# A change to a kernel

A Trainium2 kernel in Tile for eight cores. Each change is traced through the code before it is run; then its result is given, and at the end why.

## The inputs

From the reference program:

~~~python
kernel_name = 'mk_prb_d2_jaxref_r8_6604c0'
~~~

The reference program's inputs, by name, type and shape, before any split over the cores:

~~~text
L0_attn_x: bfloat16 [16, 512, 128]
L0_attn_W: bfloat16 [128, 128]
L0_attn_k_norm_w: bfloat16 [8]
L0_attn_o_norm_w: bfloat16 [128]
L0_attn_o_norm_b: bfloat16 [128]
L0_attn_eta_raw: bfloat16 [16]
L0_attn_lam_logit: bfloat16 [16]
L0_ffn_w1_w: bfloat16 [512, 128]
L0_ffn_w1_s: bfloat16 [512]
L0_ffn_w2_w: bfloat16 [512, 128]
L0_ffn_w2_s: bfloat16 [512]
L0_ffn_h1_w: bfloat16 [512, 512]
L0_ffn_h1_s: bfloat16 [512]
L0_ffn_h2_w: bfloat16 [512, 512]
L0_ffn_h2_s: bfloat16 [512]
L0_ffn_w3_w: bfloat16 [128, 512]
L0_ffn_w3_s: bfloat16 [128]
L1_attn_Wq: bfloat16 [128, 128]
L1_attn_bq: bfloat16 [128]
L1_attn_Wk: bfloat16 [128, 128]
L1_attn_bk: bfloat16 [128]
L1_attn_Wv: bfloat16 [128, 128]
L1_attn_bv: bfloat16 [128]
L1_attn_Wo: bfloat16 [128, 128]
L1_attn_bo: bfloat16 [128]
L1_attn_gamma: bfloat16 [16]
L1_ffn_W: bfloat16 [128, 128]
L1_ffn_b: bfloat16 [128]
L1_ffn_V_r: bfloat16 [128, 32]
L1_ffn_C: bfloat16 [128, 32]
~~~

## The kernel

This version passes the check below. Parts that the changes do not touch are left out, as marked.

~~~python
import numpy as np
from concourse import mybir
dt = mybir.dt
A = mybir.AluOpType
F = mybir.ActivationFunctionType
X = mybir.AxisListType
BF = dt.bfloat16
FP = dt.float32
def input_shard_spec():
    return {"L0_attn_x": (("core_a", "core_b", "hbm"), None, None)}
def _tables():
    p = np.arange(128)
    c32 = np.arange(32)
    cols = {}
    parts = []
    off = 0
    def add(name, a):
        nonlocal off
        a = np.asarray(a, np.float32).reshape(128, -1)
        cols[name] = (off, off + a.shape[1])
        parts.append(a)
        off += a.shape[1]
# ... lines 23 to 52 left out
    add("ex", np.tile(np.concatenate([tri, np.arange(1, 17)])[None], (128, 1)))
# ... lines 54 to 59 left out
def kernel(tc, ins, outs):
# ... lines 61 to 64 left out
    NB = bf_np.shape[1]
    tab_bf = nc.inline_tensor(bf_np.astype(ml_dtypes.bfloat16), name="tab_bf")
    V, S, G, T = nc.vector, nc.scalar, nc.gpsimd, nc.tensor
    import contextlib
    with contextlib.ExitStack() as es:
        cp = es.enter_context(tc.sbuf_pool(name="cp", bufs=1))
        wk = es.enter_context(tc.sbuf_pool(name="wk", bufs=2))
        w1p = es.enter_context(tc.sbuf_pool(name="w1p", bufs=1))
        pa = es.enter_context(tc.psum_pool(name="pa", bufs=4))
        pc = es.enter_context(tc.psum_pool(name="pc", bufs=2))
        pt = es.enter_context(tc.psum_pool(name="pt", bufs=2))
        def pbig(name="big"):
            return pa.tile([128, 512], FP, name=name, tag="big")
        def ptr(name="tr"):
            return pt.tile([128, 1024], BF, name=name, tag="tr")
        def perm(ap):
            return ap.rearrange("p (g h d) -> p g d h", g=4, h=4, d=8)
        NOS = mybir.DependencyInfo(mybir.DependencyClass.NoSync, mybir.DependencyReason.DATA)
        def after(x, y_):
            tc.add_manual_dep(x.ins, y_.ins.name, NOS, reason="table phase")
        pre = S.preload_act_table_set("natural_log_exp_and_others")
        VA = cp.tile([32, 32], BF, name="VA")
        VR = cp.tile([32, 128], BF, name="VR")
        G.memset(VA[:], 0.0)
        G.memset(VR[:], 0.0)
        cb = cp.tile([128, NB], BF, name="cb")
        xB = cp.tile([128, 8, 128], BF, name="xB")
# ... lines 92 to 98 left out
        def wload(name, rows, ncol, eng):
            k = rows // 128
            t = cp.tile([128, k, ncol], BF, name="ld_" + name)
            eng.dma_start(out=t[:], in_=ins[name][:, :].rearrange("(k p) f -> p k f", p=128))
            return t
        nc.sync.dma_start(out=xB[:, 4:8], in_=xsrc[:, 4:8])
        W0 = wload("L0_attn_W", 128, 128, nc.sync)
        nc.sync.dma_start(out=cb[:, c1:NB], in_=tab_bf[:, c1:NB])
        w1 = wload("L0_ffn_w1_w", 512, 128, nc.sync)
        w2 = wload("L0_ffn_w2_w", 512, 128, nc.sync)
        VROW = {}
        r = 0
        for s, n in (("L0_ffn_w1_s", 4), ("L0_ffn_w2_s", 4), ("L0_ffn_h1_s", 4), ("L0_ffn_h2_s", 4), ("L0_ffn_w3_s", 1),
                     ("L0_attn_o_norm_w", 1), ("L0_attn_o_norm_b", 1), ("L1_attn_bq", 1), ("L1_attn_bk", 1),
                     ("L1_attn_bv", 1), ("L1_attn_bo", 1), ("L1_ffn_b", 1)):
            G.dma_start(out=VR[r:r + n, :], in_=ins[s][:].rearrange("(k p) -> k p", p=128))
            VROW[s] = r
            r += n
        h1 = wload("L0_ffn_h1_w", 512, 512, nc.sync)
        h2 = wload("L0_ffn_h2_w", 512, 512, nc.sync)
        w3 = wload("L0_ffn_w3_w", 128, 512, nc.sync)
        Wq = wload("L1_attn_Wq", 128, 128, nc.sync)
        Wk = wload("L1_attn_Wk", 128, 128, nc.sync)
        Wv = wload("L1_attn_Wv", 128, 128, nc.sync)
        Wo = wload("L1_attn_Wo", 128, 128, nc.sync)
        LW = wload("L1_ffn_W", 128, 128, nc.sync)
        LV = wload("L1_ffn_V_r", 128, 32, nc.sync)
        LC = wload("L1_ffn_C", 128, 32, nc.sync)
        def c(name):
            a, b = cols[name]
            return cb[:, a:b]
        ident = c("ident")
        hmask = c("hmask")
        epsc = cp.tile([128, 2], FP, name="epsc")
        G.memset(epsc[:, 0:1], 1e-5)
        G.memset(epsc[:, 1:2], float(np.finfo(np.float32).eps) * 1e-5)
        rm = cp.tile([128, 4], FP, name="rm")
        V.tensor_copy(rm[:], c("rm"))
        eo = cp.tile([128, 2], FP, name="eo")
        V.tensor_copy(eo[:], c("eo"))
        tpa = ptr("pa0")
        T.transpose(tpa[0:32, 0:32], VA[:], ident[0:32, 0:32])
        VAT = cp.tile([32, 4], BF, name="VAT")
        V.tensor_copy(VAT[:], tpa[0:32, 0:4])
        MM = cp.tile([32, 2, 4], BF, name="MM")
        V.tensor_tensor(MM[:], VAT[:, 0:2].unsqueeze(2).to_broadcast([32, 2, 4]),
                        c("rm")[0:32].unsqueeze(1).to_broadcast([32, 2, 4]), A.mult)
        ppv = pbig("ppv")
        T.matmul(ppv[:, 0:4], c("ind")[0:32, :], VAT[:], start=True, stop=True)
        T.matmul(ppv[:, 4:12], c("indg")[0:32, :], MM[:].rearrange("p a b -> p (a b)"), start=True, stop=True)
        pv = cp.tile([128, 12], FP, name="pv")
        V.tensor_copy(pv[:], ppv[:, 0:12])
        kwc = pv[:, 3:4]
        lg = cp.tile([128, 5], FP, name="lg")
        et = cp.tile([128, 5], FP, name="et")
        def small_params():
# ... lines 155 to 160 left out
            lp = cp.tile([128, 5], FP, name="lp")
            V.tensor_scalar(lp[:], lg[:], 1.0, None, A.add)
            ll = cp.tile([128, 5], FP, name="ll")
# ... lines 164 to 166 left out
            lnl = cp.tile([128, 5], FP, name="lnl")
# ... lines 168 to 171 left out
            bp = cp.tile([128, 5], FP, name="bp")
# ... lines 173 to 177 left out
        ext = cp.tile([128, 136, 4], FP, name="ext")
        dtri = cp.tile([128, 120, 4], BF, name="dtri")
        lamb = cp.tile([128, 16, 4], BF, name="lamb")
        dm = cp.tile([128, 2, 4], BF, name="dm")
        dmf = cp.tile([128, 4], FP, name="dmf")
        lam16 = cp.tile([128, 1], FP, name="lam16")
        DG = cp.tile([128, 32], BF, name="DG")
        i32rep = cp.tile([128, 16, 32], BF, name="i32rep")
        resetr = cp.tile([128, 256], BF, name="resetr")
        lng = cp.tile([128, 1], FP, name="lng")
        ramp = cp.tile([128, 512], FP, name="ramp")
        Gq = cp.tile([128, 512], BF, name="Gq")
        def decay_tables():
            G.tensor_tensor(ext[:], c("ex").unsqueeze(2).to_broadcast([128, 136, 4]),
                            lnlam4.unsqueeze(1).to_broadcast([128, 136, 4]), A.mult)
            S.activation(ext[:], ext[:], F.Exp)
            G.tensor_copy(lamb[:], ext[:, 120:136])
            V.tensor_tensor(dtri[:], ext[:, 0:120], bp4.unsqueeze(1).to_broadcast([128, 120, 4]), A.mult)
            m15 = cp.tile([128, 1], FP, name="m15")
            G.tensor_copy(m15[:], c("m15"))
            S.activation(dmf[:], lnlam4, F.Exp, scale=m15[:])
            V.tensor_tensor(dmf[:], dmf[:], bp4, A.mult)
            for i in range(2):
                V.tensor_scalar(dm[:, i], dmf[:], eo[:, i:i + 1], None, A.mult)
            S.activation(lam16[:], lnlam_p, F.Exp, scale=16.0)
            V.tensor_scalar(DG[:], c("i32"), lam16[:], None, A.mult)
            V.tensor_scalar(lng[:], pv[:, 2:3], 1e-30, None, A.max)
            S.activation(lng[:], lng[:], F.Ln)
            return S.activation(Gq[:], ramp[:], F.Exp, scale=lng[:])
        def const_tables():
            G.iota(ramp[:], pattern=[[1, 512]], base=0, channel_multiplier=0, allow_small_or_imprecise_dtypes=True)
            G.tensor_copy(i32rep[:], c("i32").unsqueeze(1).to_broadcast([128, 16, 32]))
            G.tensor_copy(resetr[:].rearrange("p (f n) -> p f n", n=8),
                          c("reset").unsqueeze(1).to_broadcast([128, 32, 8]))
        xT = cp.tile([128, 2, 512], BF, name="xT")
        xnT = cp.tile([128, 2, 512], BF, name="xnT")
        kT = cp.tile([128, 2, 512], BF, name="kT")
        fT = cp.tile([128, 2, 512], BF, name="fT")
        kG = cp.tile([128, 2, 16, 32], BF, name="kG")
        phase = {"ln": pre}
        def rstd(psum, eps_i, name):
            n = psum.shape[-1]
            r = wk.tile([128, n], FP, name=name + "l")
            i_ln = S.activation(r[:], psum, F.Ln, bias=epsc[:, eps_i:eps_i + 1])
            if phase["ln"] is not None:
                after(i_ln, phase["ln"])
            r2 = wk.tile([128, n], BF, name=name + "r")
            last = S.activation(r2[:], r[:], F.Exp, scale=-0.5)
            return r2, last
        def layernorm(src_bf, dst, nm, cen):
            n = src_bf.shape[-1]
            pp_ = pbig(nm + "c")
            ps = pp_[:, 0:n]
            T.matmul(ps, c(cen), src_bf, start=True, stop=True)
            sq = wk.tile([128, n], BF, name="sqh")
            S.activation(sq[:], ps, F.Square)
            pq_ = pbig(nm + "v")
            pv_ = pq_[:, 0:n]
            T.matmul(pv_, c("ones"), sq[:], start=True, stop=True)
            r, _ = rstd(pv_, 0, "lnh")
            V.tensor_tensor(dst, ps, r[:], A.mult)
        def front(b):
            tp = ptr("xtr")
            for k in range(4):
                T.transpose(tp[:, 128 * k:128 * k + 128], xB[:, 4 * b + k, :], ident)
            if b:
                S.activation(xT[:, b], tp[:, 0:512], F.Copy)
            else:
                V.tensor_copy(xT[:, b], tp[:, 0:512])
            ps = pbig("c0")
            T.matmul(ps[:], c("cen"), xT[:, b], start=True, stop=True)
            pcp = pbig("cP")
            T.matmul(pcp[:], c("cenP"), xT[:, b], start=True, stop=True)
            sq = wk.tile([128, 512], BF, name="sq")
            S.activation(sq[:], ps[:], F.Square)
            p2 = pbig("kss")
            T.matmul(p2[:], c("hm8"), sq[:], start=True, stop=False)
            T.matmul(p2[:], c("epsn"), sq[:], start=False, stop=True)
            pv_ = pbig("v0")
            T.matmul(pv_[:], c("ones"), sq[:], start=True, stop=True)
            rr, _ = rstd(p2[:], 1, "kr")
            V.scalar_tensor_tensor(kT[:, b], pcp[:], kwc, rr[:], A.mult, A.mult)
            r0, last = rstd(pv_[:], 0, "ln")
            V.tensor_tensor(xnT[:, b], ps[:], r0[:], A.mult)
            return last
        def front2(b):
            sq2 = wk.tile([128, 512], BF, name="sq")
            S.activation(sq2[:], kT[:, b], F.Square)
            p3 = pbig("kss2")
            T.matmul(p3[:], c("hm"), sq2[:], start=True, stop=True)
            S.activation(fT[:, b], p3[:], F.Identity, scale=bp_p, bias=1.0)
        def wtrans(dst_ap, blocks):
            n = len(blocks)
            for i0 in range(0, n, 8):
                bl = blocks[i0:i0 + 8]
                tp = ptr("wtr")
                for i, a in enumerate(bl):
                    T.transpose(tp[:, 128 * i:128 * i + 128], a, ident)
                S.activation(dst_ap[:, 128 * i0:128 * (i0 + len(bl))], tp[:, 0:128 * len(bl)], F.Copy)
        def wtrans_perm(dst, src, permcol=True):
            tp = ptr("wtr")
            T.transpose(tp[:, 0:128], src, ident)
            if permcol:
                V.tensor_copy(dst.rearrange("p (g d h) -> p g d h", g=4, d=8, h=4), perm(tp[:, 0:128]))
            else:
                V.tensor_copy(dst, tp[:, 0:128])
        WT = cp.tile([128, 128], BF, name="WT")
        wtrans_perm(WT[:], W0[:, 0, :])
        pvn = cp.tile([128, 32], FP, name="pvn")
        pvb = cp.tile([128, 32], BF, name="pvb")
        pvp = cp.tile([128, 2], FP, name="pvp")
        bias0 = cp.tile([128, 384], BF, name="bias0")
        one5 = cp.tile([32, 512], BF, name="one5")
        VOB = cp.tile([32, 128], BF, name="VOB")
        w12T = cp.tile([128, 1024], BF, name="w12T")
        h1T = cp.tile([128, 4, 512], BF, name="h1T")
        h2T = cp.tile([128, 4, 512], BF, name="h2T")
        w3T = cp.tile([128, 512], BF, name="w3T")
        w3s = cp.tile([128, 512], BF, name="w3s")
        def pcol(n, k=0):
            return pvn[:, VROW[n] + k:VROW[n] + k + 1]
        def vec_params():
            tpv = ptr("pvr")
            T.transpose(tpv[:, 0:32], VR[:], ident[0:32, 0:32])
            V.tensor_copy(pvn[:], tpv[:, 0:32])
            G.tensor_copy(pvb[:], pvn[:])
            pq2 = pbig("bqk")
            rb = VROW["L1_attn_bq"]
            T.matmul(pq2[:, 0:2], c("pmT"), pvb[:, rb:rb + 2], start=True, stop=True)
            V.tensor_copy(pvp[:], pq2[:, 0:2])
            pb = pbig("bias0")
            def sel(n):
                return ident[0:32, VROW[n]:VROW[n] + 1].to_broadcast([32, 128])
            b0kv = pb[:, 0:256].rearrange("p (g w f) -> p g w f", g=4, w=2)
            for i, n in enumerate(("L1_attn_bk", "L1_attn_bv")):
                for g in range(4):
                    T.matmul(b0kv[:, g, i], sel(n),
                             VR[:, 32 * g:32 * g + 32].rearrange("p (h d) -> p d h", h=4), start=True, stop=True)
            T.matmul(pb[:, 256:384], sel("L1_attn_bo"), VR[:], start=True, stop=False)
            T.matmul(pb[:, 256:384], sel("L1_ffn_b"), VR[:], start=False, stop=True)
            V.tensor_copy(bias0[:], pb[:, 0:384])
            G.memset(one5[:], 1.0)
            ro = VROW["L0_attn_o_norm_b"]
            rof = cp.tile([32, 1], FP, name="rof")
            G.tensor_copy(rof[:], ident[0:32, ro:ro + 1])
            G.tensor_scalar(VOB[:], VR[:], rof[:], None, A.mult)
        def ffn_weights():
            wtrans(w12T[:], [w1[:, k, :] for k in range(4)] + [w2[:, k, :] for k in range(4)])
            G.tensor_scalar(w3s[:], w3[:, 0, :], pcol("L0_ffn_w3_s"), None, A.mult)
        def ffn_weights2():
            for hT, h in ((h1T, h1), (h2T, h2)):
                for i in (0, 2):
                    wtrans(hT[:, i:i + 2].rearrange("p a b -> p (a b)"),
                           [h[:, o, 128 * (i + j):128 * (i + j) + 128] for j in range(2) for o in range(4)])
            wtrans(w3T[:], [w3s[:, 128 * k:128 * k + 128] for k in range(4)])
        Xt = cp.tile([128, 2, 16, 2, 32], BF, name="Xt")
        def solve(b):
            kg = wk.tile([128, 16, 32], BF, name="kg")
            V.transpose(kg[:], kT[:, b].rearrange("p (c t) -> p t c", t=16))
            tpk = ptr("kGt")
            for n in range(16):
                for g in range(4):
                    gs = slice(32 * g, 32 * g + 32)
                    T.transpose(tpk[gs, 32 * n:32 * n + 32], kT[gs, b, 32 * n:32 * n + 32], c("i32")[gs, :])
            ps = pbig("s")
            for t in range(16):
                for g in range(4):
                    T.matmul(ps[32 * g:32 * g + 32, 32 * t:32 * t + 32],
                             xnT[:, b].rearrange("p (c t) -> p t c", t=16)[:, t, :],
                             WT[:, 32 * g:32 * g + 32], start=True, stop=True)
            S.activation(Xt[:, b, :, 0, :], ps[:].rearrange("p (t f) -> p t f", t=16), F.Copy)
            S.activation(kG[:, b].rearrange("p a b -> p (a b)"), tpk[:, 0:512], F.Copy)
            G.tensor_tensor(Xt[:, b, :, 1, :].rearrange("p t (d h) -> p t d h", h=4),
                            kg[:].rearrange("p t (d h) -> p t d h", h=4),
                            lamb[:].unsqueeze(2).to_broadcast([128, 16, 8, 4]), A.mult)
            pr = w1p.tile([128, 120, 32], BF, name="pr")
            o = 0
            for j in range(15):
                n = 15 - j
                V.tensor_tensor(pr[:, o:o + n], kg[:, j + 1:16],
                                kg[:, j:j + 1].to_broadcast([128, n, 32]), A.mult)
                o += n
            t1 = w1p.tile([128, 120, 16], BF, name="t1")
            V.tensor_tensor(t1[:], pr[:, :, 0:16], pr[:, :, 16:32], A.add)
            t2 = w1p.tile([128, 120, 8], BF, name="t2")
            V.tensor_tensor(t2[:], t1[:, :, 0:8], t1[:, :, 8:16], A.add)
            t3 = wk.tile([128, 120, 4], BF, name="t3")
            V.tensor_tensor(t3[:], t2[:, :, 0:4], t2[:, :, 4:8], A.add)
            N = wk.tile([128, 120, 4], BF, name="N")
            V.tensor_tensor(N[:], t3[:], dtri[:], A.mult)
            o = 0
            for j in range(15):
                n = 15 - j
                tm = wk.tile([128, 15, 64], BF, name="tm")
                V.tensor_tensor(
                    tm[:, 0:n].rearrange("p n (q h) -> p n q h", h=4),
                    Xt[:, b, j].rearrange("p w (d h) -> p (w d) h", h=4).unsqueeze(1).to_broadcast([128, n, 16, 4]),
                    N[:, o:o + n].unsqueeze(2).to_broadcast([128, n, 16, 4]), A.mult)
                xs = Xt[:, b, j + 1:16].rearrange("p t w f -> p t (w f)")
                V.tensor_tensor(xs, xs, tm[:, 0:n], A.add)
                o += n
        nhf = cp.tile([128, 2, 4, 512], BF, name="nhf")
        def ffn_a(b, prev):
            hh = wk.tile([128, 4, 512], BF, name="hh")
            for k in range(4):
                p1 = pbig("w1")
                T.matmul(p1[:], w12T[:, 128 * k:128 * k + 128], xnT[:, b], start=True, stop=True)
                a = wk.tile([128, 512], BF, name="sil")
                i_s = S.activation(a[:], p1[:], F.Silu, scale=pcol("L0_ffn_w1_s", k))
                for q in prev:
                    after(i_s, q)
                p2 = pbig("w2")
                T.matmul(p2[:], w12T[:, 512 + 128 * k:512 + 128 * k + 128], xnT[:, b], start=True, stop=True)
                a2 = wk.tile([128, 512], BF, name="lin")
                S.activation(a2[:], p2[:], F.Identity, scale=pcol("L0_ffn_w2_s", k))
                G.tensor_tensor(hh[:, k], a[:], a2[:], A.mult)
            return hh, i_s
        def ffn_b(b, hh, prev):
            for li, hT in (("L0_ffn_h1_s", h1T), ("L0_ffn_h2_s", h2T)):
                nh = wk.tile([128, 4, 512], BF, name="nh") if hT is h1T else nhf[:, b]
                for k in range(4):
                    p1 = pbig("hl")
                    for i in range(4):
                        T.matmul(p1[:], hT[:, i, 128 * k:128 * k + 128], hh[:, i], start=(i == 0), stop=(i == 3))
                    i_g = S.activation(nh[:, k], p1[:], F.Gelu, scale=pcol(li, k))
                    for q in prev:
                        after(i_g, q)
                hh = nh
            return i_g
        WqT = cp.tile([128, 128], BF, name="WqT")
        WkT = cp.tile([128, 128], BF, name="WkT")
        WvT = cp.tile([128, 128], BF, name="WvT")
        WoT = cp.tile([128, 128], BF, name="WoT")
        kvT = cp.tile([128, 4, 64], BF, name="kvT")
        WoM = cp.tile([128, 4, 128], BF, name="WoM")
        VC = cp.tile([128, 2, 128], BF, name="VC")
        WeT = cp.tile([128, 128], BF, name="WeT")
        def l1_weights():
            wtrans_perm(WqT[:], Wq[:, 0, :])
            wtrans_perm(WkT[:], Wk[:, 0, :])
            wtrans_perm(WvT[:], Wv[:, 0, :])
            wtrans_perm(WoT[:], Wo[:, 0, :], permcol=False)
            pwo = pbig("wo")
            T.matmul(pwo[:, 0:128], c("pmT"), WoT[:], start=True, stop=True)
            G.tensor_copy(kvT[:, :, 0:32], WkT[:].rearrange("p (g f) -> p g f", g=4))
            G.tensor_copy(kvT[:, :, 32:64], WvT[:].rearrange("p (g f) -> p g f", g=4))
            for i in range(4):
                V.tensor_scalar(WoM[:, i], pwo[:, 0:128], rm[:, i:i + 1], None, A.mult)
            G.memset(VC[:], 0.0)
            tpv = ptr("wtr")
            T.transpose(tpv[0:32, 0:128], LV[:, 0, :], ident)
            T.transpose(tpv[0:32, 128:256], LC[:, 0, :], ident)
            V.tensor_copy(VC[0:32, 0], tpv[0:32, 0:128])
            V.tensor_copy(VC[0:32, 1], tpv[0:32, 128:256])
            pw = pbig("weff")
            T.matmul(pw[:, 0:128], VC[:, 0], VC[:, 1], start=True, stop=False)
            T.matmul(pw[:, 0:128], LW[:, 0, :], ident, start=False, stop=True)
            V.tensor_copy(WeT[:], pw[:, 0:128])
        y = cp.tile([128, 2, 4, 128], BF, name="y")
        def scan_prep(b):
            KT = wk.tile([128, 512], BF, name="KT")
            WTt = wk.tile([128, 512], BF, name="WTt")
            V.transpose(KT[:].rearrange("p (c t) -> p t c", t=16), Xt[:, b, :, 1, :])
            V.transpose(WTt[:].rearrange("p (c t) -> p t c", t=16), Xt[:, b, :, 0, :])
            KG = wk.tile([128, 16, 32], BF, name="KG")
            WG = wk.tile([128, 16, 32], BF, name="WG")
            tpg = ptr("KWt")
            for n in range(16):
                for g in range(4):
                    gs = slice(32 * g, 32 * g + 32)
                    T.transpose(tpg[gs, 32 * n:32 * n + 32], KT[gs, 32 * n:32 * n + 32], c("i32")[gs, :])
            S.activation(KG[:].rearrange("p a b -> p (a b)"), tpg[:, 0:512], F.Copy)
            for n in range(16):
                for g in range(4):
                    gs = slice(32 * g, 32 * g + 32)
                    T.transpose(tpg[gs, 512 + 32 * n:512 + 32 * n + 32], WTt[gs, 32 * n:32 * n + 32], c("i32")[gs, :])
            S.activation(WG[:].rearrange("p a b -> p (a b)"), tpg[:, 512:1024], F.Copy)
            kdm = wk.tile([128, 16, 2, 32], BF, name="kdm")
            for e in range(2):
                G.tensor_tensor(kdm[:, :, e].rearrange("p n (d h) -> p n d h", h=4),
                                kG[:, b].rearrange("p n (d h) -> p n d h", h=4),
                                dm[:, e].unsqueeze(1).unsqueeze(1).to_broadcast([128, 16, 8, 4]), A.mult)
            PT = wk.tile([128, 16, 2, 32], BF, name="PT")
            for hf in range(2):
                pp = pbig("P")
                for g in range(4):
                    gs = slice(32 * g, 32 * g + 32)
                    T.matmul(pp[gs, :], DG[gs, :], i32rep[gs].rearrange("p a b -> p (a b)"), start=True, stop=True)
                for n in range(8):
                    for g in range(4):
                        gs = slice(32 * g, 32 * g + 32)
                        T.matmul(pp[gs, 64 * n:64 * n + 64], KG[gs, 8 * hf + n],
                                 kdm[gs, 8 * hf + n].rearrange("p e f -> p (e f)"), start=False, stop=True,
                                 skip_group_check=True)
                V.tensor_tensor(PT[:, 8 * hf:8 * hf + 8].rearrange("p n e f -> p (n e) f"),
                                pp[:].rearrange("p (n f) -> p n f", f=32),
                                hmask.unsqueeze(1).to_broadcast([128, 16, 32]), A.mult)
            return KT, WTt, WG, kdm, PT
        def chain(b, KT, WTt, WG, kdm, PT):
            Sa = wk.tile([128, 33, 32], BF, name="Sa")
            G.memset(Sa[:, 0], 0.0)
            for ci in range(31):
                n, e = ci // 2, ci % 2
                pch = pc.tile([128, 32], FP, name="ch", tag="ch")
                for g in range(4):
                    gs = slice(32 * g, 32 * g + 32)
                    T.matmul(pch[gs, :], kdm[gs, n, e], WG[gs, n], start=True, stop=(ci == 0))
                if ci:
                    for g in range(4):
                        gs = slice(32 * g, 32 * g + 32)
                        T.matmul(pch[gs, :], PT[gs, n, e], Sa[gs, ci], start=False, stop=True)
                S.activation(Sa[:, ci + 1], pch[:], F.Copy)
            return KT, WTt, Sa
        x1s = [cp.tile([128, 512], BF, name=f"x1_{b}") for b in range(2)]
        xn2s = [cp.tile([128, 512], BF, name=f"xn2_{b}") for b in range(2)]
        Cz = cp.tile([128, 2, 32, 8], BF, name="Cz")
        G.memset(Cz[:], 0.0)
        lay = [dict(), dict()]
        def post(b, h, KT, WTt, Sa):
            x1, xn2 = x1s[b], xn2s[b]
            hs = slice(256 * h, 256 * h + 256)
            Sm = wk.tile([128, 16, 32], BF, name="Sm")
            for q in range(2):
                V.tensor_tensor(Sm[:, 8 * q:8 * q + 8], Sa[:, 16 * h + 8 * q:16 * h + 8 * q + 8],
                                hmask.unsqueeze(1).to_broadcast([128, 8, 32]), A.mult)
            pwt = pbig("w")
            for ci in range(16):
                for g in range(4):
                    gs = slice(32 * g, 32 * g + 32)
                    tk = 256 * h + 16 * ci
                    T.matmul(pwt[gs, 16 * ci:16 * ci + 16], Sm[gs, ci], KT[gs, tk:tk + 16], start=True, stop=True)
            w1_ = wk.tile([128, 256], BF, name="w1_")
            V.tensor_tensor(w1_[:], pwt[:, 0:256], WTt[:, hs], A.add)
            w2_ = wk.tile([128, 256], BF, name="w2_")
            V.tensor_tensor(w2_[:], w1_[:], fT[:, b, hs], A.mult)
            yt = wk.tile([128, 256], BF, name="yt")
            layernorm(w2_[:], yt[:], "lo", "cenPN")
            pw3 = pbig("w3")
            p3 = pw3[:, 0:256]
            T.matmul(p3, ident, xT[:, b, hs], start=True, stop=False)
            T.matmul(p3, VOB[:], one5[:, 0:256], start=False, stop=False)
            for i in range(4):
                T.matmul(p3, w3T[:, 128 * i:128 * i + 128], nhf[:, b, i, hs], start=False, stop=(i == 3))
            V.scalar_tensor_tensor(x1[:, hs], yt[:], pcol("L0_attn_o_norm_w"), p3, A.mult, A.add)
            layernorm(x1[:, hs], xn2[:, hs], "l1", "cen")
        def layer1(b, h):
            x1, xn2 = x1s[b], xn2s[b]
            hs = slice(256 * h, 256 * h + 256)
            xh = xn2[:, hs]
            pq = pbig("q")
            T.matmul(pq[:, 0:256], WqT[:], xh, start=True, stop=True)
            T.matmul(pq[:, 256:512], WkT[:], xh, start=True, stop=True)
            qG = wk.tile([128, 256], BF, name="qG")
            V.scalar_tensor_tensor(qG[:], pq[:, 0:256], pvp[:, 0:1], Gq[:, hs], A.add, A.mult)
            qm = wk.tile([128, 4, 256], BF, name="qm")
            for i in range(4):
                V.tensor_scalar(qm[:, i], qG[:], rm[:, i:i + 1], None, A.mult)
            k1 = wk.tile([128, 256], BF, name="k1")
            S.activation(k1[:], pq[:, 256:512], F.Identity, bias=pvp[:, 1:2])
            kv = wk.tile([128, 8, 64], BF, name="kv")
            pkv = pbig("kv")
            for g in range(4):
                gs = slice(32 * g, 32 * g + 32)
                T.matmul(pkv[gs, :].rearrange("p (n f) -> p n f", n=8), c("ones")[:, 0:32],
                         bias0[:, 64 * g:64 * g + 64].unsqueeze(1).to_broadcast([128, 8, 64]),
                         start=True, stop=True)
            for n in range(8):
                for g in range(4):
                    gs = slice(32 * g, 32 * g + 32)
                    tk = 256 * h + 32 * n
                    T.matmul(pkv[gs, 64 * n:64 * n + 64], xn2[:, tk:tk + 32], kvT[:, g],
                             start=False, stop=True, skip_group_check=True)
            S.activation(kv[:].rearrange("p n f -> p (n f)"), pkv[:], F.Copy)
            pd_ = pbig("dS")
            pd = pd_[:, 0:256]
            if h:
                Sp = lay[b]["S1"][:].rearrange("p (f n) -> p f n", n=8)
                G.tensor_copy(Cz[:, b, :, 0:1], Sp[:, :, 7:8])
                T.matmul(pd, ident, Cz[:, b].rearrange("p f n -> p (f n)"), start=True, stop=True)
            for n in range(8):
# ... lines 558 to 561 left out
            S1 = wk.tile([128, 256], BF, name="S1", bufs=4)
            V.tensor_tensor_scan(S1[:], resetr[:], pd, 0.0, A.mult, A.add)
            lay[b]["S1"] = S1
            sc = wk.tile([128, 8, 128], BF, name="sc")
            R = wk.tile([128, 4, 256], BF, name="R")
            def scores(q):
                psc = pbig("sc")
                for n in range(4):
                    for g in range(4):
                        gs = slice(32 * g, 32 * g + 32)
                        tk = 32 * (4 * q + n)
                        T.matmul(psc[gs, 128 * n:128 * n + 128], k1[gs, tk:tk + 32], qm[gs, :, tk:tk + 32],
                                 start=True, stop=True)
                V.tensor_tensor(sc[:, 4 * q:4 * q + 4].rearrange("p n (h i) -> p (n h) i", i=32),
                                psc[:].rearrange("p (n i) -> p n i", i=32),
                                c("causal").unsqueeze(1).to_broadcast([128, 16, 32]), A.mult)
            def readout(q):
                pr_ = pbig("R")
                for n in range(4):
                    for g in range(4):
                        gs = slice(32 * g, 32 * g + 32)
                        m = 4 * q + n
                        tk = 32 * m
                        o_ = pr_[gs, 128 * n:128 * n + 128]
                        first = m == 0 and h == 0
                        T.matmul(o_, kv[gs, m, 32:64], sc[gs, m], start=True, stop=first)
                        if not first:
                            st = S1[gs].rearrange("p (f n) -> p n f", n=8)[:, m - 1] if m else Sp[gs, :, 7]
                            T.matmul(o_, st, qm[gs, :, tk:tk + 32], start=False, stop=True)
                S.activation(R[:, :, 128 * q:128 * q + 128].rearrange("p h (n i) -> p n h i", i=32),
                             pr_[:].rearrange("p (n h i) -> p n h i", n=4, h=4), F.Copy)
            scores(0)
            scores(1)
            readout(0)
            readout(1)
            po_ = pbig("o")
            po = po_[:, 0:256]
            T.matmul(po.rearrange("p (k f) -> p k f", k=2), c("ones"),
                     bias0[:, 256:384].unsqueeze(1).to_broadcast([128, 2, 128]), start=True, stop=True)
            for k in range(2):
                o_ = po[:, 128 * k:128 * k + 128]
                T.matmul(o_, xn2[:, 256 * h + k:256 * h + 256:2], WeT[:], start=False, stop=True, skip_group_check=True)
                T.matmul(o_, x1[:, 256 * h + k:256 * h + 256:2], ident, start=False, stop=True, skip_group_check=True)
            for k in range(2):
                o_ = po[:, 128 * k:128 * k + 128]
                for i in range(4):
                    T.matmul(o_, R[:, i, k::2], WoM[:, i], start=False, stop=True, skip_group_check=True)
            S.activation(y[:, b, 2 * h:2 * h + 2].rearrange("p k f -> p (k f)"), po, F.Copy)
        const_tables()
        front(0)
        lf = front(1)
        decay_tables()
        solve(0)
        front2(0)
        front2(1)
        vec_params()
        ffn_weights()
        hh0, i0 = ffn_a(0, [lf])
        hh1, i1 = ffn_a(1, [lf])
        ffn_weights2()
        l1_weights()
        g0 = ffn_b(0, hh0, [i0, i1])
        g1 = ffn_b(1, hh1, [i0, i1])
        pre2 = S.preload_act_table_set("natural_log_exp_and_others")
        after(pre2, g0)
        after(pre2, g1)
        phase["ln"] = pre2
        p0 = scan_prep(0)
        ch0 = chain(0, *p0)
        solve(1)
        p1 = scan_prep(1)
        ch1 = chain(1, *p1)
        every = cp.tile([128, 4, 8, 256], BF, name="every")
        oo = out[:, :, :].flatten().rearrange("(r u p f) -> u p r f", r=8, u=4, p=128)
        with tc.collective(replica_groups=[list(range(8))], shared_outs=[every[:]], sems=4) as cc:
            for u in range(4):
                b, h = u // 2, u % 2
                post(b, h, *(ch0, ch1)[b])
                layer1(b, h)
                cc.remote_dma_broadcast_einops(every[:, u], y[:, b, 2 * h:2 * h + 2].rearrange("p k f -> p (k f)"),
                                               remote_sem=cc.sems[u], repeat="R p f -> S p R f")
            for u in range(4):
                cc.wait_inc(cc.sems[u], 16, acquire=[every[:, u]])
                nc.sync.dma_start(out=oo[u], in_=every[:, u])
~~~

## The check

Each version is built for the chip and then run in the instruction-level simulator with its race detector on. The run must end, and the outputs must be finite and agree with the reference within bounds. A version can fail by a data race, a semaphore race, a deadlock, NaN or inf, wrong values, a read of memory that it has not written, or a refusal by the build. The simulator fills memory that was never written with NaN and refuses most reads of bytes that still belong to an earlier tile. Tile gives a tile its slot at its first write; tiles of one tag take their slots in the order in which the code first writes them, while other ready work may be reordered; a deadlock over slots is found when the kernel is built.

## Change 1, to the kernel above

~~~diff
--- before.py
+++ after.py
@@ -70,13 +70,12 @@
         cp = es.enter_context(tc.sbuf_pool(name="cp", bufs=1))
         wk = es.enter_context(tc.sbuf_pool(name="wk", bufs=2))
         w1p = es.enter_context(tc.sbuf_pool(name="w1p", bufs=1))
-        pa = es.enter_context(tc.psum_pool(name="pa", bufs=4))
+        pa = es.enter_context(tc.psum_pool(name="pa", bufs=3))
         pc = es.enter_context(tc.psum_pool(name="pc", bufs=2))
-        pt = es.enter_context(tc.psum_pool(name="pt", bufs=2))
-        def pbig(name="big"):
-            return pa.tile([128, 512], FP, name=name, tag="big")
-        def ptr(name="tr"):
-            return pt.tile([128, 1024], BF, name=name, tag="tr")
+        def pbig(name="big", st="A"):
+            return pa.tile([128, 512], FP, name=name, tag="big" + st)
+        def ptr(name="tr", st="B"):
+            return pa.tile([128, 1024], BF, name=name, tag="big" + st)
         def perm(ap):
             return ap.rearrange("p (g h d) -> p g d h", g=4, h=4, d=8)
         NOS = mybir.DependencyInfo(mybir.DependencyClass.NoSync, mybir.DependencyReason.DATA)
@@ -111,7 +110,7 @@
         for s, n in (("L0_ffn_w1_s", 4), ("L0_ffn_w2_s", 4), ("L0_ffn_h1_s", 4), ("L0_ffn_h2_s", 4), ("L0_ffn_w3_s", 1),
                      ("L0_attn_o_norm_w", 1), ("L0_attn_o_norm_b", 1), ("L1_attn_bq", 1), ("L1_attn_bk", 1),
                      ("L1_attn_bv", 1), ("L1_attn_bo", 1), ("L1_ffn_b", 1)):
-            G.dma_start(out=VR[r:r + n, :], in_=ins[s][:].rearrange("(k p) -> k p", p=128))
+            (G if r < 19 else nc.scalar).dma_start(out=VR[r:r + n, :], in_=ins[s][:].rearrange("(k p) -> k p", p=128))
             VROW[s] = r
             r += n
         h1 = wload("L0_ffn_h1_w", 512, 512, nc.sync)
@@ -143,7 +142,7 @@
         MM = cp.tile([32, 2, 4], BF, name="MM")
         V.tensor_tensor(MM[:], VAT[:, 0:2].unsqueeze(2).to_broadcast([32, 2, 4]),
                         c("rm")[0:32].unsqueeze(1).to_broadcast([32, 2, 4]), A.mult)
-        ppv = pbig("ppv")
+        ppv = pbig("ppv", "B")
         T.matmul(ppv[:, 0:4], c("ind")[0:32, :], VAT[:], start=True, stop=True)
         T.matmul(ppv[:, 4:12], c("indg")[0:32, :], MM[:].rearrange("p a b -> p (a b)"), start=True, stop=True)
         pv = cp.tile([128, 12], FP, name="pv")
@@ -224,20 +223,20 @@
             r2 = wk.tile([128, n], BF, name=name + "r")
             last = S.activation(r2[:], r[:], F.Exp, scale=-0.5)
             return r2, last
-        def layernorm(src_bf, dst, nm, cen):
+        def layernorm(src_bf, dst, nm, cen, st):
             n = src_bf.shape[-1]
-            pp_ = pbig(nm + "c")
+            pp_ = pbig(nm + "c", st)
             ps = pp_[:, 0:n]
             T.matmul(ps, c(cen), src_bf, start=True, stop=True)
             sq = wk.tile([128, n], BF, name="sqh")
             S.activation(sq[:], ps, F.Square)
-            pq_ = pbig(nm + "v")
+            pq_ = pbig(nm + "v", st)
             pv_ = pq_[:, 0:n]
             T.matmul(pv_, c("ones"), sq[:], start=True, stop=True)
             r, _ = rstd(pv_, 0, "lnh")
             V.tensor_tensor(dst, ps, r[:], A.mult)
         def front(b):
-            tp = ptr("xtr")
+            tp = ptr("xtr", "AB"[b])
             for k in range(4):
                 T.transpose(tp[:, 128 * k:128 * k + 128], xB[:, 4 * b + k, :], ident)
             if b:
@@ -246,14 +245,14 @@
                 V.tensor_copy(xT[:, b], tp[:, 0:512])
             ps = pbig("c0")
             T.matmul(ps[:], c("cen"), xT[:, b], start=True, stop=True)
-            pcp = pbig("cP")
+            pcp = pbig("cP", "B")
             T.matmul(pcp[:], c("cenP"), xT[:, b], start=True, stop=True)
             sq = wk.tile([128, 512], BF, name="sq")
             S.activation(sq[:], ps[:], F.Square)
             p2 = pbig("kss")
             T.matmul(p2[:], c("hm8"), sq[:], start=True, stop=False)
             T.matmul(p2[:], c("epsn"), sq[:], start=False, stop=True)
-            pv_ = pbig("v0")
+            pv_ = pbig("v0", "B")
             T.matmul(pv_[:], c("ones"), sq[:], start=True, stop=True)
             rr, _ = rstd(p2[:], 1, "kr")
             V.scalar_tensor_tensor(kT[:, b], pcp[:], kwc, rr[:], A.mult, A.mult)
@@ -266,21 +265,24 @@
             p3 = pbig("kss2")
             T.matmul(p3[:], c("hm"), sq2[:], start=True, stop=True)
             S.activation(fT[:, b], p3[:], F.Identity, scale=bp_p, bias=1.0)
-        def wtrans(dst_ap, blocks):
+        def wtrans(dst_ap, blocks, dve=False):
             n = len(blocks)
             for i0 in range(0, n, 8):
                 bl = blocks[i0:i0 + 8]
                 tp = ptr("wtr")
                 for i, a in enumerate(bl):
                     T.transpose(tp[:, 128 * i:128 * i + 128], a, ident)
-                S.activation(dst_ap[:, 128 * i0:128 * (i0 + len(bl))], tp[:, 0:128 * len(bl)], F.Copy)
+                if dve:
+                    V.tensor_copy(dst_ap[:, 128 * i0:128 * (i0 + len(bl))], tp[:, 0:128 * len(bl)])
+                else:
+                    S.activation(dst_ap[:, 128 * i0:128 * (i0 + len(bl))], tp[:, 0:128 * len(bl)], F.Copy)
         def wtrans_perm(dst, src, permcol=True):
             tp = ptr("wtr")
             T.transpose(tp[:, 0:128], src, ident)
             if permcol:
-                V.tensor_copy(dst.rearrange("p (g d h) -> p g d h", g=4, d=8, h=4), perm(tp[:, 0:128]))
+                S.activation(dst.rearrange("p (g d h) -> p g d h", g=4, d=8, h=4), perm(tp[:, 0:128]), F.Copy)
             else:
-                V.tensor_copy(dst, tp[:, 0:128])
+                S.activation(dst, tp[:, 0:128], F.Copy)
         WT = cp.tile([128, 128], BF, name="WT")
         wtrans_perm(WT[:], W0[:, 0, :])
         pvn = cp.tile([128, 32], FP, name="pvn")
@@ -299,13 +301,13 @@
         def vec_params():
             tpv = ptr("pvr")
             T.transpose(tpv[:, 0:32], VR[:], ident[0:32, 0:32])
-            V.tensor_copy(pvn[:], tpv[:, 0:32])
+            S.activation(pvn[:], tpv[:, 0:32], F.Copy)
             G.tensor_copy(pvb[:], pvn[:])
-            pq2 = pbig("bqk")
+            pq2 = pbig("bqk", "B")
             rb = VROW["L1_attn_bq"]
             T.matmul(pq2[:, 0:2], c("pmT"), pvb[:, rb:rb + 2], start=True, stop=True)
-            V.tensor_copy(pvp[:], pq2[:, 0:2])
-            pb = pbig("bias0")
+            S.activation(pvp[:], pq2[:, 0:2], F.Copy)
+            pb = pbig("bias0", "B")
             def sel(n):
                 return ident[0:32, VROW[n]:VROW[n] + 1].to_broadcast([32, 128])
             b0kv = pb[:, 0:256].rearrange("p (g w f) -> p g w f", g=4, w=2)
@@ -315,20 +317,20 @@
                              VR[:, 32 * g:32 * g + 32].rearrange("p (h d) -> p d h", h=4), start=True, stop=True)
             T.matmul(pb[:, 256:384], sel("L1_attn_bo"), VR[:], start=True, stop=False)
             T.matmul(pb[:, 256:384], sel("L1_ffn_b"), VR[:], start=False, stop=True)
-            V.tensor_copy(bias0[:], pb[:, 0:384])
+            S.activation(bias0[:], pb[:, 0:384], F.Copy)
             G.memset(one5[:], 1.0)
             ro = VROW["L0_attn_o_norm_b"]
             rof = cp.tile([32, 1], FP, name="rof")
             G.tensor_copy(rof[:], ident[0:32, ro:ro + 1])
             G.tensor_scalar(VOB[:], VR[:], rof[:], None, A.mult)
         def ffn_weights():
-            wtrans(w12T[:], [w1[:, k, :] for k in range(4)] + [w2[:, k, :] for k in range(4)])
-            G.tensor_scalar(w3s[:], w3[:, 0, :], pcol("L0_ffn_w3_s"), None, A.mult)
+            wtrans(w12T[:], [w1[:, k, :] for k in range(4)] + [w2[:, k, :] for k in range(4)], dve=True)
         def ffn_weights2():
             for hT, h in ((h1T, h1), (h2T, h2)):
                 for i in (0, 2):
                     wtrans(hT[:, i:i + 2].rearrange("p a b -> p (a b)"),
-                           [h[:, o, 128 * (i + j):128 * (i + j) + 128] for j in range(2) for o in range(4)])
+                           [h[:, o, 128 * (i + j):128 * (i + j) + 128] for j in range(2) for o in range(4)], dve=(hT is h1T))
+            G.tensor_scalar(w3s[:], w3[:, 0, :], pcol("L0_ffn_w3_s"), None, A.mult)
             wtrans(w3T[:], [w3s[:, 128 * k:128 * k + 128] for k in range(4)])
         Xt = cp.tile([128, 2, 16, 2, 32], BF, name="Xt")
         def solve(b):
@@ -339,7 +341,7 @@
                 for g in range(4):
                     gs = slice(32 * g, 32 * g + 32)
                     T.transpose(tpk[gs, 32 * n:32 * n + 32], kT[gs, b, 32 * n:32 * n + 32], c("i32")[gs, :])
-            ps = pbig("s")
+            ps = pbig("s", "B")
             for t in range(16):
                 for g in range(4):
                     T.matmul(ps[32 * g:32 * g + 32, 32 * t:32 * t + 32],
@@ -350,6 +352,8 @@
             G.tensor_tensor(Xt[:, b, :, 1, :].rearrange("p t (d h) -> p t d h", h=4),
                             kg[:].rearrange("p t (d h) -> p t d h", h=4),
                             lamb[:].unsqueeze(2).to_broadcast([128, 16, 8, 4]), A.mult)
+            return kg
+        def subst(b, kg):
             pr = w1p.tile([128, 120, 32], BF, name="pr")
             o = 0
             for j in range(15):
@@ -417,22 +421,22 @@
             wtrans_perm(WkT[:], Wk[:, 0, :])
             wtrans_perm(WvT[:], Wv[:, 0, :])
             wtrans_perm(WoT[:], Wo[:, 0, :], permcol=False)
-            pwo = pbig("wo")
+            pwo = pbig("wo", "B")
             T.matmul(pwo[:, 0:128], c("pmT"), WoT[:], start=True, stop=True)
             G.tensor_copy(kvT[:, :, 0:32], WkT[:].rearrange("p (g f) -> p g f", g=4))
             G.tensor_copy(kvT[:, :, 32:64], WvT[:].rearrange("p (g f) -> p g f", g=4))
             for i in range(4):
-                V.tensor_scalar(WoM[:, i], pwo[:, 0:128], rm[:, i:i + 1], None, A.mult)
+                S.activation(WoM[:, i], pwo[:, 0:128], F.Copy, scale=rm[:, i:i + 1])
             G.memset(VC[:], 0.0)
             tpv = ptr("wtr")
             T.transpose(tpv[0:32, 0:128], LV[:, 0, :], ident)
             T.transpose(tpv[0:32, 128:256], LC[:, 0, :], ident)
-            V.tensor_copy(VC[0:32, 0], tpv[0:32, 0:128])
-            V.tensor_copy(VC[0:32, 1], tpv[0:32, 128:256])
-            pw = pbig("weff")
+            S.activation(VC[0:32, 0], tpv[0:32, 0:128], F.Copy)
+            S.activation(VC[0:32, 1], tpv[0:32, 128:256], F.Copy)
+            pw = pbig("weff", "B")
             T.matmul(pw[:, 0:128], VC[:, 0], VC[:, 1], start=True, stop=False)
             T.matmul(pw[:, 0:128], LW[:, 0, :], ident, start=False, stop=True)
-            V.tensor_copy(WeT[:], pw[:, 0:128])
+            S.activation(WeT[:], pw[:, 0:128], F.Copy)
         y = cp.tile([128, 2, 4, 128], BF, name="y")
         def scan_prep(b):
             KT = wk.tile([128, 512], BF, name="KT")
@@ -459,7 +463,7 @@
                                 dm[:, e].unsqueeze(1).unsqueeze(1).to_broadcast([128, 16, 8, 4]), A.mult)
             PT = wk.tile([128, 16, 2, 32], BF, name="PT")
             for hf in range(2):
-                pp = pbig("P")
+                pp = pbig("P", "B")
                 for g in range(4):
                     gs = slice(32 * g, 32 * g + 32)
                     T.matmul(pp[gs, :], DG[gs, :], i32rep[gs].rearrange("p a b -> p (a b)"), start=True, stop=True)
@@ -494,13 +498,14 @@
         G.memset(Cz[:], 0.0)
         lay = [dict(), dict()]
         def post(b, h, KT, WTt, Sa):
+            st = "AB"[h]
             x1, xn2 = x1s[b], xn2s[b]
             hs = slice(256 * h, 256 * h + 256)
             Sm = wk.tile([128, 16, 32], BF, name="Sm")
             for q in range(2):
                 V.tensor_tensor(Sm[:, 8 * q:8 * q + 8], Sa[:, 16 * h + 8 * q:16 * h + 8 * q + 8],
                                 hmask.unsqueeze(1).to_broadcast([128, 8, 32]), A.mult)
-            pwt = pbig("w")
+            pwt = pbig("w", st)
             for ci in range(16):
                 for g in range(4):
                     gs = slice(32 * g, 32 * g + 32)
@@ -511,20 +516,21 @@
             w2_ = wk.tile([128, 256], BF, name="w2_")
             V.tensor_tensor(w2_[:], w1_[:], fT[:, b, hs], A.mult)
             yt = wk.tile([128, 256], BF, name="yt")
-            layernorm(w2_[:], yt[:], "lo", "cenPN")
-            pw3 = pbig("w3")
+            layernorm(w2_[:], yt[:], "lo", "cenPN", st)
+            pw3 = pbig("w3", st)
             p3 = pw3[:, 0:256]
             T.matmul(p3, ident, xT[:, b, hs], start=True, stop=False)
             T.matmul(p3, VOB[:], one5[:, 0:256], start=False, stop=False)
             for i in range(4):
                 T.matmul(p3, w3T[:, 128 * i:128 * i + 128], nhf[:, b, i, hs], start=False, stop=(i == 3))
             V.scalar_tensor_tensor(x1[:, hs], yt[:], pcol("L0_attn_o_norm_w"), p3, A.mult, A.add)
-            layernorm(x1[:, hs], xn2[:, hs], "l1", "cen")
+            layernorm(x1[:, hs], xn2[:, hs], "l1", "cen", st)
         def layer1(b, h):
+            st = "AB"[h]
             x1, xn2 = x1s[b], xn2s[b]
             hs = slice(256 * h, 256 * h + 256)
             xh = xn2[:, hs]
-            pq = pbig("q")
+            pq = pbig("q", st)
             T.matmul(pq[:, 0:256], WqT[:], xh, start=True, stop=True)
             T.matmul(pq[:, 256:512], WkT[:], xh, start=True, stop=True)
             qG = wk.tile([128, 256], BF, name="qG")
@@ -535,7 +541,7 @@
             k1 = wk.tile([128, 256], BF, name="k1")
             S.activation(k1[:], pq[:, 256:512], F.Identity, bias=pvp[:, 1:2])
             kv = wk.tile([128, 8, 64], BF, name="kv")
-            pkv = pbig("kv")
+            pkv = pbig("kv", st)
             for g in range(4):
                 gs = slice(32 * g, 32 * g + 32)
                 T.matmul(pkv[gs, :].rearrange("p (n f) -> p n f", n=8), c("ones")[:, 0:32],
@@ -548,7 +554,7 @@
                     T.matmul(pkv[gs, 64 * n:64 * n + 64], xn2[:, tk:tk + 32], kvT[:, g],
                              start=False, stop=True, skip_group_check=True)
             S.activation(kv[:].rearrange("p n f -> p (n f)"), pkv[:], F.Copy)
-            pd_ = pbig("dS")
+            pd_ = pbig("dS", st)
             pd = pd_[:, 0:256]
             if h:
                 Sp = lay[b]["S1"][:].rearrange("p (f n) -> p f n", n=8)
@@ -565,7 +571,7 @@
             sc = wk.tile([128, 8, 128], BF, name="sc")
             R = wk.tile([128, 4, 256], BF, name="R")
             def scores(q):
-                psc = pbig("sc")
+                psc = pbig("sc", st)
                 for n in range(4):
                     for g in range(4):
                         gs = slice(32 * g, 32 * g + 32)
@@ -576,7 +582,7 @@
                                 psc[:].rearrange("p (n i) -> p n i", i=32),
                                 c("causal").unsqueeze(1).to_broadcast([128, 16, 32]), A.mult)
             def readout(q):
-                pr_ = pbig("R")
+                pr_ = pbig("R", st)
                 for n in range(4):
                     for g in range(4):
                         gs = slice(32 * g, 32 * g + 32)
@@ -586,15 +592,15 @@
                         first = m == 0 and h == 0
                         T.matmul(o_, kv[gs, m, 32:64], sc[gs, m], start=True, stop=first)
                         if not first:
-                            st = S1[gs].rearrange("p (f n) -> p n f", n=8)[:, m - 1] if m else Sp[gs, :, 7]
-                            T.matmul(o_, st, qm[gs, :, tk:tk + 32], start=False, stop=True)
+                            stt = S1[gs].rearrange("p (f n) -> p n f", n=8)[:, m - 1] if m else Sp[gs, :, 7]
+                            T.matmul(o_, stt, qm[gs, :, tk:tk + 32], start=False, stop=True)
                 S.activation(R[:, :, 128 * q:128 * q + 128].rearrange("p h (n i) -> p n h i", i=32),
                              pr_[:].rearrange("p (n h i) -> p n h i", n=4, h=4), F.Copy)
             scores(0)
             scores(1)
             readout(0)
             readout(1)
-            po_ = pbig("o")
+            po_ = pbig("o", st)
             po = po_[:, 0:256]
             T.matmul(po.rearrange("p (k f) -> p k f", k=2), c("ones"),
                      bias0[:, 256:384].unsqueeze(1).to_broadcast([128, 2, 128]), start=True, stop=True)
@@ -610,36 +616,48 @@
         const_tables()
         front(0)
         lf = front(1)
+        kg0 = solve(0)
         decay_tables()
-        solve(0)
+        ffn_weights()
+        vec_params()
+        kg1 = solve(1)
+        ffn_weights2()
+        subst(0, kg0)
         front2(0)
         front2(1)
-        vec_params()
-        ffn_weights()
         hh0, i0 = ffn_a(0, [lf])
         hh1, i1 = ffn_a(1, [lf])
-        ffn_weights2()
         l1_weights()
+        p0 = scan_prep(0)
+        ch0 = chain(0, *p0)
+        subst(1, kg1)
         g0 = ffn_b(0, hh0, [i0, i1])
         g1 = ffn_b(1, hh1, [i0, i1])
         pre2 = S.preload_act_table_set("natural_log_exp_and_others")
         after(pre2, g0)
         after(pre2, g1)
         phase["ln"] = pre2
-        p0 = scan_prep(0)
-        ch0 = chain(0, *p0)
-        solve(1)
         p1 = scan_prep(1)
         ch1 = chain(1, *p1)
         every = cp.tile([128, 4, 8, 256], BF, name="every")
         oo = out[:, :, :].flatten().rearrange("(r u p f) -> u p r f", r=8, u=4, p=128)
         with tc.collective(replica_groups=[list(range(8))], shared_outs=[every[:]], sems=4) as cc:
-            for u in range(4):
+            def send(u):
                 b, h = u // 2, u % 2
-                post(b, h, *(ch0, ch1)[b])
-                layer1(b, h)
                 cc.remote_dma_broadcast_einops(every[:, u], y[:, b, 2 * h:2 * h + 2].rearrange("p k f -> p (k f)"),
                                                remote_sem=cc.sems[u], repeat="R p f -> S p R f")
+            post(0, 0, *ch0)
+            post(0, 1, *ch0)
+            layer1(0, 0)
+            send(0)
+            layer1(0, 1)
+            send(1)
+            post(1, 0, *ch1)
+            post(1, 1, *ch1)
+            layer1(1, 0)
+            send(2)
+            layer1(1, 1)
+            send(3)
             for u in range(4):
                 cc.wait_inc(cc.sems[u], 16, acquire=[every[:, u]])
                 nc.sync.dma_start(out=oo[u], in_=every[:, u])
~~~

### Trace

1. The diff, in order.
- Pools: `pa` goes from 4 to 3 buffers and gains two tags, `bigA` and `bigB`. `pt` disappears and `ptr` tiles move into `pa`, by default with tag `bigB`.
- `VR` loads: rows from r = 19 on move to the `nc.scalar` queue.
- `ppv`, `cP`, `v0`, `bqk`, `bias0`, `s`, `wo`, `weff` and `P` move to `bigB`; `xtr` alternates over `"AB"[b]`.
- `layernorm`, `post` and `layer1` take `st`, which is `"AB"[h]`; the local state operand becomes `stt`.
- `wtrans` gets a `dve` option; `wtrans_perm`, `vec_params` and `l1_weights` evacuate on ScalarE.
- The `w3s` product moves from `ffn_weights` to `ffn_weights2`.
- `solve` ends after the `Xt[:, b, :, 1, :]` write and returns `kg`; the rest becomes `subst(b, kg)`.
- The main sequence is reordered, and `send(u)` carries the broadcast.

2. PSUM space. `[128, 512]` fp32 is 2048 bytes per partition, and `[128, 1024]` bf16 is also 2048 bytes, so each tile is one bank. Before: 4 + 2 + 2 = 8 banks. After: 3 (`bigA`) + 3 (`bigB`) + 2 (`ch`) = 8. The Trainium skill's PSUM page gives 8 banks per partition, so it fits exactly.

3. `VR` rows. Running r through the list gives 0, 4, 8, 12, 16, 17, 18, 19, 20, 21, 22, 23. The first seven go to GpSimd and the last five to the scalar queue. The rows are disjoint, and each follows `G.memset(VR[:], 0.0)`, whose overlap Tile tracks. The reader `T.transpose(tpv[:, 0:32], VR[:], ...)` comes later and depends on all of them.

4. Slots in the opening part. In code order `bigB` gets pa0, ppv, wtr (for `WT`), cP, v0, xtr of b=1, cP, v0, kGt, s. `bigA` gets xtr of b=0, c0, kss, c0, kss. Does any tile wait on a reader that needs a tile three places later in its own tag? `cP` is read by the `kT` product, which needs `rr` from `kss` in A. `c0` is last read by the `xnT` product, which needs `v0` in B, directly after `cP`. In front(1), `v0` can take the slot of an earlier `bigB` tile such as front(0)'s `v0`, whose reader is traced earlier and does not depend on it. No cycle is found here.

5. Call order at the main sequence. Before:
`lf = front(1)`, `decay_tables()`, `solve(0)`.
After:
`lf = front(1)`, `kg0 = solve(0)`, `decay_tables()`.
What does the shortened `solve` read that `decay_tables` writes? The split falls after this statement, which stays in `solve`:
`G.tensor_tensor(Xt[:, b, :, 1, :]..., kg[:]..., lamb[:].unsqueeze(2).to_broadcast([128, 16, 8, 4]), A.mult)`.
The operand `lamb` is 16 x 4 bf16 values per partition.

6. Who writes `lamb`? It is created by `lamb = cp.tile([128, 16, 4], BF, name="lamb")` with no initial value. The only printed write is `G.tensor_copy(lamb[:], ext[:, 120:136])` inside `decay_tables`. That function in turn produces `ext` by `G.tensor_tensor(ext[:], ...)` and `S.activation(ext[:], ext[:], F.Exp)`.

7. Could an unseen line write `lamb` earlier? The left-out lines 155 to 177 stand in or around `small_params`, before `lamb` is created. The lines between its creation and the first `solve` call are printed, apart from lines 558 to 561, which sit in the loop `for n in range(8):` of `layer1`, called much later. `const_tables`, `front`, `wtrans_perm` and the creation statements do not name `lamb`. So no write precedes the read in code order.

8. Could reordering put the write first? Dependencies follow the traced order. The read in `solve(0)` is traced first, and the copy in `decay_tables` is a later write to the same bytes. That makes a write-after-read edge, so the copy has to follow the multiplication. Both also run on GpSimd. The read therefore meets a tile that has had no first write, on every schedule. For b = 0 all t = 0..15 of `Xt[:, 0, t, 1, :]` come from it. For `solve(1)`, called after `decay_tables()`, the values are present, so the fault lies in the first call alone.

9. Other table readers. `subst(0, kg0)` reads `dtri` and is called after `decay_tables`. `front2` reads `bp_p`, defined in left-out lines around `small_params`; its position only gets later. `scan_prep` reads `dm`, `DG` and `kG` later still.

10. `kg` lifetime. `kg0` and `kg1` are both alive before `subst(0, kg0)`. The tag has `bufs=2`, and only two are ever made, so no third first write waits.

11. `pvn` and `w3s`. `ffn_weights()` now precedes `vec_params()`, but the `pcol` product was moved to `ffn_weights2`, called after it. `wtrans(w3T[:], ...)` follows the product in the same function, so those reads have writers.

12. ScalarE evacuations. They read PSUM and write SBUF, which the Trainium skill's PSUM page allows for ScalarE. `F.Copy` with `scale=rm[:, i:i + 1]` is a `[128, 1]` pointer scale; the ScalarE page describes such scales as per-partition operands, though it does not single out Copy. The fp32 `rm` has its writer at the top.

13. The tail. For u = 0, `post(0, 0)` uses A tiles w, loc, lov, w3, l1c, l1v; `loc` waits for `lov`, the next one, and three slots suffice. `post(0, 1)` does the same in B. `layer1(0, 0)` writes `lay[0]["S1"]` before `layer1(0, 1)` reads it. The sends go in order 0, 1, 2, 3, each after its `y` slice is written, with the same `cc.sems[u]` and the wait of 16. In PSUM `chain(0)` before `ffn_b` uses only the `ch` tag, and its inputs are finished `scan_prep` outputs. Nothing here comes before the fault of step 8.

14. Weighing. The PSUM regrouping fits the banks and its slot orders show no cycle. Copy with a pointer scale is a minor doubt. The certain fault is the read of `lamb` in `solve(0)` ahead of its only write. The tile has no written bytes when that instruction is traced or run, so the forecast is a failure by a read of memory never written. If the read were let through, NaN would follow in `Xt`, but the read itself is met first.

Verdict before the run: it reads memory that it has not written, or goes out of bounds (chance of passing: 3 in 100).

### Result

The version read memory that it had not written, or went out of bounds.

~~~text
concourse.bass_interp.WorkerFailure: Worker process crashed during simulation: 1 (exit code 1), 2 (exit code 1), 3 (exit code 1), 4 (exit code 1), 5 (exit code 1), 6 (exit code 1), 7 (exit code 1), 8 (exit code 1)
Worker 1 raised RuntimeError: Attempt to read data for sbuf tensor lamb_203 (id: 37) accessed memory that's uninitialized
(The other workers' errors are in this exception's `raised`, and on stderr.)
~~~

## Trying a fix

Steps 5 to 8 found this fault: `lamb_203` in the message is `lamb`, read by the `Xt[:, b, :, 1, :]` product in `solve(0)` before `decay_tables()`. The product must follow that call; at the head of `subst` it does, and `solve(0)` stays early.

~~~diff
--- before.py
+++ after.py
@@ -350,9 +350,9 @@
             S.activation(Xt[:, b, :, 0, :], ps[:].rearrange("p (t f) -> p t f", t=16), F.Copy)
             S.activation(kG[:, b].rearrange("p a b -> p (a b)"), tpk[:, 0:512], F.Copy)
+            return kg
+        def subst(b, kg):
             G.tensor_tensor(Xt[:, b, :, 1, :].rearrange("p t (d h) -> p t d h", h=4),
                             kg[:].rearrange("p t (d h) -> p t d h", h=4),
                             lamb[:].unsqueeze(2).to_broadcast([128, 16, 8, 4]), A.mult)
-            return kg
-        def subst(b, kg):
             pr = w1p.tile([128, 120, 32], BF, name="pr")
             o = 0
~~~

Both `subst` calls follow `decay_tables()`, so `lamb` is written before either product, and each product still precedes the substitution and `scan_prep` that read `Xt`. The two `kg` tiles already live until `subst` and fit two buffers; no tile or bank is added. A second fault in the reordered tail or in the Copy with a pointer scale could have been hidden, but the build had passed and none shows in the code. Chance of passing: 88 in 100.

The patched version passed the check.

The run confirms that `lamb` is written before both products read it; the patched version was not run on a chip. It cures the fault by a real dependency and keeps `solve(0)` early. For the second half, whose `lamb` was already written, the product is now traced in `subst(1, kg1)` instead of `solve(1)`, a small part of the change given up. The call order of `decay_tables()` and `solve(0)` is another place to mend.

## Why change 1 failed

The deciding rule, that a version can fail by a read of memory that it has not written, comes from the check's statement. Traced order decides which write a read depends on, so a write traced later cannot supply it.

Before the change, the order `decay_tables()`, `solve(0)` protected these lines.

A chip would be harmed too (not run): the code itself makes the first half's `Xt` use whatever bytes lay in `lamb`.

The trace in hindsight. Steps 5 to 8 decided it and hold. Step 7 says openly which unseen lines lie where, and the message agrees that none of them wrote the table first. The patched version keeps the bank grouping and the ScalarE lines, so its pass bears out the absence of a slot deadlock in steps 4 and 13, and settles the doubt of step 12 on `F.Copy` with a pointer scale for the build and the simulator; nothing is settled for a chip. The trace named no second fault, and the passing run showed none.

To carry over. When a function, or the first half of a split one, is called earlier, list every tile that the part called earlier still reads, and check that each one's writer is still called before it in code order; here the read of `lamb` stayed in `solve`, and the change calls `solve(0)` before `decay_tables()`, while the later half, `subst(0, kg0)`, is called after it.
